# A change to a kernel

A Trainium2 kernel in raw Bass. Each change is traced through the code before it is run; then its result is given, and at the end why.

## The inputs

From the reference program:

~~~python
kernel_name = 'mk_adaln_ffn_d1_seqx_r4_637a3e'
_drawn_inputs = setup_inputs
def setup_inputs(seed: int=0):
    np.random.seed(seed)
    _w = jnp.asarray
    def _rec_inputs():
        import jax
        import jax.numpy as jnp
        _rk = jax.random.key(seed)
        x = -0.000125 + 0.9999 * jax.random.normal(jax.random.fold_in(_rk, 1), (32, 64, 256), jnp.float32)
        _lenS = 64 - jax.random.randint(jax.random.fold_in(_rk, 7), (32,), 0, max(1, 64 // 4) + 1, jnp.int32)
        _lenS2 = 64 - jax.random.randint(jax.random.fold_in(_rk, 8), (32,), 0, max(1, 64 // 4) + 1, jnp.int32)
        cond_1024 = jax.random.uniform(jax.random.fold_in(_rk, 11), (32, 256), jnp.float32, 0.0, 0.999927)
        return (x, cond_1024)
    x, cond_1024 = _rec_inputs()
    def _L0_cond_setup():
        import jax, jax.numpy as jnp
        import numpy as np
        DT = 0.001
        key = jax.random.key(seed)
        k1, k2 = jax.random.split(key)
        inputs = jax.random.normal(k1, (16, 512, 256), dtype=jnp.float32)
        initial_state = jax.random.uniform(k2, (16, 256), dtype=jnp.float32)
        return {'inputs': inputs, 'initial_state': initial_state}
    _L0_cond_all = _L0_cond_setup()
    _L0_cond_in = {k: v for k, v in _L0_cond_all.items() if k in ()}
    del _L0_cond_all
    def _L0_ffn_setup():
        import jax, jax.numpy as jnp
        import numpy as np
        HID, FFN, E, K = (256, 1024, 8, 2)
        CAP_FACTOR = 1.25
        key = jax.random.key(seed)
        k1, k2, k3, k4 = jax.random.split(key, 4)
        B, T = (4, 512)
        x = jax.random.normal(k1, (B, T, HID), dtype=jnp.float32)
        router_w = jax.random.normal(k2, (E, HID), dtype=jnp.float32) * 0.02
        w1 = jax.random.normal(k3, (E, HID, FFN), dtype=jnp.float32) * 0.02
        w2 = jax.random.normal(k4, (E, FFN, HID), dtype=jnp.float32) * 0.02
        return {'x': x, 'router_w': router_w, 'w1': w1, 'w2': w2}
    _L0_ffn_all = _L0_ffn_setup()
    _L0_ffn_in = {k: v for k, v in _L0_ffn_all.items() if k in ('router_w', 'w1', 'w2')}
    del _L0_ffn_all
    return {'x': x, 'cond_1024': cond_1024, 'L0_ffn_router_w': _L0_ffn_in['router_w'], 'L0_ffn_w1': _L0_ffn_in['w1'], 'L0_ffn_w2': _L0_ffn_in['w2']}
def setup_inputs(seed=0):
    import zlib
    import numpy as np
    out = dict(_drawn_inputs(seed))
    spreads = {}
    factors = {}
    for name, (base, spread) in spreads.items():
        noise = np.random.default_rng([zlib.crc32(name.encode()), seed]).standard_normal(out[name].shape)
        drawn = base * np.exp(spread * noise) if base else spread * noise
        out[name] = jnp.asarray(drawn.astype(out[name].dtype))
    for name, factor in factors.items():
        out[name] = (out[name] * factor).astype(out[name].dtype)
    return out
~~~

## The kernel

This version passes the check below. Parts that the changes do not touch are left out, as marked.

~~~python
from contextlib import ExitStack
import concourse.bass as bass
import numpy as np
from concourse import mybir
F32 = mybir.dt.float32
F32R = mybir.dt.float32r
BF16 = mybir.dt.bfloat16
I32 = mybir.dt.int32
U32 = mybir.dt.uint32
ALU = mybir.AluOpType
ACT = mybir.ActivationFunctionType
AX_X = mybir.AxisListType.X
P = 128
# ... lines 14 to 20 left out
def adaln_ffn_kernel(nc, x, cond, router_w, w1, w2, out):
    B, T, H = x.shape
    E, _, FFN = w1.shape
    N = B * T
    TILES = N // P
    BPT = P // T
    KC = H // P
# ... lines 28 to 30 left out
    ST = 2
    SLOTS = ST * P
    PAIRS = P
    HALF = PAIRS // 2
    EVENTS = P
    JM = 8
    D = E // 2
    MI = 3
    LIST = 2 * JM
    FINE = 2.0 ** -17
    X_MAX = RUN_MAX / (T * float(DT)) - 0.05
    WARM_START = 8
# ... lines 43 to 49 stand in the diff
    out_tiles = out.rearrange("(j h) t c -> (h t) j c", h=BPT)
    out_rows = out.rearrange("b t c -> (b t) c")
    x_in_rows = x.rearrange("b t c -> (b t) c")
    w1_rows = w1.rearrange("e h f -> (e h) f")
    with ExitStack() as ctx:
        def sb(name, shape, dt=F32):
            return ctx.enter_context(nc.sbuf_tensor(name, shape, dt))
        def psum(name, shape, dt=F32):
            return ctx.enter_context(nc.psum_tensor(name, shape, dt))
        def sem(name):
# ... lines 60 to 80 stand in the diff
        first_two = sb("first_two", [P, TOP_K * E])
        desc = sb("desc", [P, E])
        cond3 = sb("cond3", [3 * B, H])
        theta = sb("theta", [3 * B, H])
        theta_r = sb("theta_r", [3 * B, H])
        theta_mid = sb("theta_mid", [3 * B, H], BF16)
        theta3 = sb("theta3", [3 * B, H], BF16)
# ... lines 88 to 95 left out
        RING = 4
# ... lines 97 to 99 left out
        floors = sb("floors", [P, RING, 2, H], BF16)
        cum_r = sb("cum_r", [P, P], F32R)
        x_hi = sb("x_hi", [P, RING, 2, H], F32R)
        x_lo = sb("x_lo", [P, RING, 2, H], F32R)
        x_bound = sb("x_bound", [P, 1])
# ... lines 105 to 116 stand in the diff
        level = sb("level", [P, ST])
        picked_more = sb("picked_more", [P, ST, 2, LIST])
        info = sb("info", [P, ST, 2], BF16)
        lead = sb("lead", [P, ST])
        lead_cum = sb("lead_cum", [P, ST, P], BF16)
        lead_ones = sb("lead_ones", [P, P], BF16)
        spikes = sb("spikes", [P, ST, H], BF16)
        spikesT = sb("spikesT", [P, KC, SLOTS], BF16)
# ... lines 125 to 133 left out
        limit = sb("limit", [P, ST, TOP_K * E])
        limit_c = sb("limit_c", [P, ST, TOP_K * E])
# ... lines 136 to 142 stand in the diff
        gate1 = sb("gate1", [P, ST])
        gate2 = sb("gate2", [P, ST])
# ... lines 145 to 150 left out
        ev_info = sb("ev_info", [P, ST, E, MI], BF16)
        ev_lane = sb("ev_lane", [P, ST, E, EVENTS], BF16)
# ... lines 153 to 155 left out
        pair_map = sb("pair_map", [P, ST, E, HALF], BF16)
# ... lines 157 to 173 left out
        NV = 1 + 1 + 2 + 2 * ST * E + ST * TOP_K
        faults = sb("faults", [P, NV])
# ... lines 176 to 200 left out
        GQ = 4
        NQ = TILES // GQ
# ... lines 203 to 211 left out
        bank = [psum(f"bank{i}", [P, 512]) for i in range(8)]
        consts = sem("consts")
        masks = sem("masks")
# ... lines 215 to 221 left out
        vec = sem("vec")
        theta_set = sem("theta_set")
        theta_rest = sem("theta_rest")
# ... lines 225 to 230 left out
        zone_set = sem("zone_set")
        x_seen = sem("x_seen")
        cums = sem("cums")
        floored = sem("floored")
# ... lines 235 to 240 stand in the diff
        more_set = sem("more_set")
        lists_set = sem("lists_set")
        fetched = sem("fetched")
# ... lines 244 to 249 stand in the diff
        info_set = sem("info_set")
        lead_set = sem("lead_set")
        lead_mats = sem("lead_mats")
# ... lines 253 to 259 left out
        exps = sem("exps")
        chose = sem("chose")
# ... lines 262 to 268 stand in the diff
        info_set2 = sem("info_set2")
        mapped = sem("mapped")
# ... lines 271 to 309 left out
        h_act = sem("h_act")
        y_mm = sem("y_mm")
# ... lines 312 to 321 stand in the diff
        turned_ps = [bank[k][:, 0:KC * P].rearrange("p (k s) -> p k s", k=KC) for k in (1, 6)]
# ... lines 323 to 329 stand in the diff
        OUT = [bank[t][:, 0:H] for t in range(ST)]
        HID = [[bank[2], bank[3]], [bank[4], bank[5]]]
        Y = [bank[6][:, 0:H], bank[7][:, 0:H]]
        csum = bank[0][:, 0:KC * P].rearrange("p (k n) -> p k n", k=KC)
        logit = bank[1][:, 0:E]
        rank_ps = bank[2][:, 0:TOP_K * E]
        total_ps = bank[3][:, 0:TOP_K * E]
        def wait_floors(engine, g):
            if g in SIGN_GROUPS:
                engine.wait_ge(signed, SIGN_GROUPS.index(g) + 1)
# ... lines 340 to 373 left out
        def _(pool):
# ... lines 375 to 382 left out
            for i in range(3):
                g.affine_select(out=ident3[i * B:(i + 1) * B, :], in_=ident3[i * B:(i + 1) * B, :],
                                compare_op=ALU.not_equal, fill=1.0, base=0, pattern=[[-1, B]],
                                channel_multiplier=1).then_inc(masks, 1)
            pool.wait_ge(masks, 3)
            g.affine_select(out=cum_seq[:, :], in_=cum_seq[:, :], compare_op=ALU.is_ge, fill=0.0, base=0,
                            pattern=[[1, P]], channel_multiplier=-1).then_inc(consts, 1)
            pool.wait_ge(consts, 6)
            g.memset(cum_seq[0:T, T:P], 0.0).then_inc(masks, 1)
            g.affine_select(out=ident[:, :], in_=ident[:, :], compare_op=ALU.not_equal, fill=1.0, base=0,
                            pattern=[[-1, P]], channel_multiplier=1).then_inc(masks, 1)
            def numbers(out, pattern, base=0, step=0):
# ... lines 395 to 428 stand in the diff
            g.memset(first_two[:, :], 0.0).then_inc(consts, 1)
# ... lines 430 to 437 stand in the diff
            pool.wait_ge(far_set, 1)
            pool.wait_ge(rows_clear, 1)
            g.indirect_dma_start(
                out=x_rows[:, 0, :], out_offset=None, in_=x_in_rows[:, :],
# ... lines 442 to 448 stand in the diff
            def gather(d):
# ... lines 450 to 466 left out
            for t in range(ST):
                pool.wait_ge(out_set, t + 1)
                g.indirect_dma_start(
                    out=out_rows[:, :], out_offset=bass.IndirectOffsetOnAxis(ap=out_index[:, t:t + 1], axis=0),
# ... lines 471 to 477 stand in the diff
                for _ in range(n):
                    nc.tensor.matmul(bank[2][:, 0:4 * P], ones_b[:, :],
                                     ones_b[:, :].unsqueeze(1).to_broadcast([P, 4, P]), start=True, stop=True)
            def cumulate(g):
# ... lines 482 to 490 left out
                pe.wait_ge(theta_set, 2)
                for i in range(2):
                    j = 2 * g + i
                    mm = nc.tensor.matmul(CUM[g % 4][:, i * H:(i + 1) * H],
                                          spread[:, BPT * j:BPT * (j + 1), :].rearrange("k b t -> k (b t)"),
                                          theta3[:, :], start=False, stop=(i == 1))
                mm.then_inc(cums, 1)
            def weigh(g):
                wait_floors(pe, g)
# ... lines 500 to 506 stand in the diff
            keep_warm(WARM_START)
            pe.wait_ge(few_in, 16)
            pe.wait_ge(masks, 5)
# ... lines 510 to 535 stand in the diff
                nc.tensor.matmul(levels_ps[t], batch_of[B:2 * B, t * P:(t + 1) * P], levels[B:2 * B, :],
                                 start=True, stop=True).then_inc(level_rows, 1)
            pe.wait_ge(more_set, 2)
            for t in range(ST):
                mm = nc.tensor.matmul(more_ps[:, t, :, :], batch_of[0:B, t * P:(t + 1) * P], more_lists[:, :], start=True, stop=True)
# ... lines 541 to 547 stand in the diff
            pe.wait_ge(info_set, 1)
            nc.tensor.matmul(lead_ps[:, 0:1], cum_tile[:, :], info[:, 0, 1:2], start=True, stop=True)
            nc.tensor.matmul(lead_ps[:, 1:2], cum_tile[:, :], info[:, 1, 1:2], start=True, stop=False)
            nc.tensor.matmul(lead_ps[:, 1:2], ones_b[:, :], info[:, 0, 1:2], start=False, stop=True).then_inc(lead_counts, 1)
            pe.wait_ge(router3_set, 1)
            for t in range(ST):
                pe.wait_ge((spikesT_out, spikesT_out2)[t], 1)
                for i, k in ((i, k) for i in range(3) for k in range(KC)):
                    mm = nc.tensor.matmul(logit_s[:, t, :], spikesT[:, k, t * P:(t + 1) * P], router3[:, i, k, :],
                                          start=(i == 0 and k == 0), stop=(i == 2 and k == KC - 1))
            mm.then_inc(logits, 1)
            keep_warm(WARM_MID[3])
            pe.wait_ge(lead_mats, ST + 1)
            pe.wait_ge(chose, 1)
            for t in range(ST):
                mm = nc.tensor.matmul(rank_ps_s[:, t, :], lead_cum[:, t, :], chosen[:, t, :], start=True, stop=(t == 0))
# ... lines 564 to 584 stand in the diff
                if d == 0:
                    pe.wait_ge(channels_set, 1)
                    pe.wait_ge(pairs_set, 1)
                for e in (2 * d, 2 * d + 1):
                    pe.wait_ge(maps_set, e + 1)
                    for t in range(ST):
                        mm = nc.tensor.matmul(MAP[d], ev_lane[:, t, e, :], ev_info[:, t, e, :],
                                              start=(n == 0), stop=(n == 2 * ST - 1))
                        n += 1
                mm.then_inc(mapped, 1)
            def take_pairs():
                pe.wait_ge(info_set2, 1)
                pe.wait_ge(pairs_mapped, E)
                for d in range(D):
                    for side in range(2):
                        at = slice(side * HALF, (side + 1) * HALF)
                        for t in range(ST):
                            mm = nc.tensor.matmul(pair_ps[at, d, :], pair_map[:, t, 2 * d + side, :], pair_info[:, t, :, 2 * d + side],
# ... lines 603 to 662 left out
            with pe.If(pe.value_load(verdict[0:1, 0:1]) != P * NV):
# ... lines 664 to 682 left out
                with pe.Fori(0, E // 2) as pair:
                    for side in range(2):
                        with pe.Fori(0, NQ) as q:
                            step = (pair * 2 + side) * NQ + q
                            pe.wait_ge(w_in[side], pair * 32 + 32)
                            for f in range(FC):
# ... lines 689 to 692 left out
                                for k in range(KC):
                                    mm = nc.tensor.matmul(bank[f % 2][:, 0:GQ * P], g_w1[:, side, k, f * P:(f + 1) * P],
# ... lines 695 to 698 left out
                            pe.wait_ge(y_add, step * GQ + 1)
                            for s in range(GQ):
                                for f in range(FC):
                                    mm = nc.tensor.matmul(bank[2 + s][:, 0:H], g_h[:, f, s * P:(s + 1) * P], g_w2[:, side, f, :],
                                                          start=(f == 0), stop=(f == FC - 1))
                            mm.then_inc(y_mm, 1)
        @block.scalar
        def _(act):
# ... lines 707 to 709 left out
            def clear_got(d):
# ... lines 711 to 721 stand in the diff
                    act.wait_ge(cums, g - RING + 1)
                nc.scalar.activation(x_hi[:, g % RING, :, :].rearrange("p j c -> p (j c)"),
                                     x_sb[:, 2 * g:2 * g + 2, :].rearrange("p j c -> p (j c)"), ACT.Relu).then_inc(rates, 1)
            def sign_floors(g):
                act.wait_ge(cums, g + 1)
                if g >= RING:
                    act.wait_ge(weighed, g - RING + 1)
# ... lines 729 to 745 stand in the diff
                for half in range(2):
# ... lines 747 to 764 stand in the diff
            nc.scalar.activation(expo[:, :, :], shifted[:, :, :], ACT.Exp).then_inc(exps, 1)
# ... lines 766 to 769 left out
            nc.scalar.activation(x_over[:, :, :].rearrange("p j c -> p (j c)"), x_sb[:, :, :].rearrange("p j c -> p (j c)"),
                                 ACT.Relu, bias=x_bound[:, 0:1], accum_out=faults[:, 0:1]).then_inc(x_seen, 1)
            def round_y(d):
# ... lines 773 to 775 left out
                nc.scalar.copy(y_hi[:, d % 2, :], y[:, d % 2, :]).then_inc(y_hi_set, 1)
# ... lines 777 to 794 left out
        def _(dve):
            v = nc.vector
            steps = [0]
            def link(ins):
                steps[0] += 1
                ins.then_inc(vec, 1)
                dve.wait_ge(vec, steps[0])
            def loose(ins):
                steps[0] += 1
                ins.then_inc(vec, 1)
            v.memset(warm[:, 0:1], 0.0).then_inc(warm_set, 1)
            v.memset(zero1[:, :], 0.0).then_inc(warm_set, 1)
# ... lines 807 to 816 stand in the diff
            link(v.tensor_scalar(theta[:, :], cond3[:, :], -1.0, HALF_ULP, ALU.add, ALU.add))
            link(v.tensor_copy(theta3[:, :], theta[:, :]))
            steps[0] += 1
            v.tensor_tensor(theta_r[:, :], theta[:, :], theta3[:, :], ALU.subtract).then_inc(vec, 1)
            dve.wait_ge(vec, steps[0])
            v.tensor_copy(theta_mid[2 * B:, :], theta_r[2 * B:, :]).then_inc(theta_rest, 1)
            dve.wait_ge(theta_rest, 1)
            v.tensor_tensor(theta3[2 * B:, :], theta_r[2 * B:, :], theta_mid[2 * B:, :], ALU.subtract).then_inc(theta_set, 1)
# ... lines 825 to 836 left out
            for g in range(XG):
# ... lines 838 to 853 left out
                if g == 3:
                    loose(v.tensor_copy(router3[:, 1, :, :], router_r[:, :, :]))
                if g == 4:
                    v.tensor_tensor(router3[:, 2, :, :], router_r[:, :, :], router3[:, 1, :, :], ALU.subtract).then_inc(router3_set, 1)
# ... lines 858 to 890 stand in the diff
            link(v.tensor_scalar(unused[:, :], list_ps[:, :, 2 * LIST], 0.0, FAR, ALU.is_equal, ALU.mult))
            v.tensor_scalar(room_left[:, :], unused[:, :], -1.0, float(CAP + 1), ALU.mult, ALU.add).then_inc(inactive_set, 1)
# ... lines 893 to 895 left out
            dve.wait_ge(vec, steps[0])
            v.tensor_tensor(chosen[:, :, :].rearrange("p t (k e) -> p t k e", k=TOP_K),
                            logit_s.unsqueeze(2).to_broadcast([P, ST, TOP_K, E]),
                            best[:, :, 0:TOP_K].unsqueeze(3).to_broadcast([P, ST, TOP_K, E]), ALU.is_equal).then_inc(chose, 1)
            dve.wait_ge(limit_set, ST)
            dve.wait_ge(chose, 1)
            loose(v.tensor_tensor(limit_c[:, :, :], limit[:, :, :], chosen[:, :, :], ALU.mult))
            dve.wait_ge(ranked, 1)
            dve.wait_ge(vec, steps[0])
            link(v.tensor_tensor(kept[:, :, :], rank_ps_s, limit_c[:, :, :], ALU.is_lt))
# ... lines 906 to 917 stand in the diff
                link(v.tensor_copy(map_got[:, d, :], MAP[d]))
                v.scalar_tensor_tensor(w1_index[:, d:d + 1], map_got[:, d, 0:1], 2 * d * H - 1 + FAR, map_got[:, d, 1:2],
                                       ALU.add, ALU.add).then_inc(indexed, 1)
            def pair_events(d):
                v.tensor_scalar(ev_pair[:, d, :], slot1[:, 0:PAIRS], map_got[:, d, 2:3], None, ALU.is_equal).then_inc(map_out, 1)
            def take_y(d):
# ... lines 924 to 926 left out
                v.tensor_scalar(y[:, d % 2, :], Y[d % 2], pair_gate[:, d:d + 1], None, ALU.mult).then_inc(y_set, 1)
            def rest_y(d):
                dve.wait_ge(y_hi_set, d + 1)
                v.tensor_tensor(y_lo[:, d % 2, :], y[:, d % 2, :], y_hi[:, d % 2, :], ALU.subtract).then_inc(y_lo_set, 1)
            make_lanes(0)
            make_lanes(1)
# ... lines 933 to 939 stand in the diff
            make_lanes(4)
# ... lines 941 to 948 left out
            v.tensor_tensor(out_index[:, :], token_no[:, :], idle_rows[:, :], ALU.add).then_inc(index_set, 1)
# ... lines 950 to 960 left out
            dve.wait_ge(vec, steps[0])
            link(v.tensor_tensor(gates[:, :, :], gates_a[:, :, :], gates_b[:, :, :], ALU.add))
            link(v.tensor_copy(pair_info[:, :, 0, :], gates[:, :, :]))
            link(v.tensor_tensor(gates_r[:, :, :], gates[:, :, :], pair_info[:, :, 0, :], ALU.subtract))
            link(v.tensor_copy(pair_info[:, :, 1, :], gates_r[:, :, :]))
            loose(v.scalar_tensor_tensor(pair_info[:, :, 3, :], slot_no[:, :].unsqueeze(2).to_broadcast([P, ST, E]), 1.0,
                                         lead[:, :].unsqueeze(2).to_broadcast([P, ST, E]), ALU.add, ALU.mult))
# ... lines 968 to 974 stand in the diff
            link(v.tensor_copy(pairs[:, :, :], pair_ps))
            link(v.tensor_tensor(pair_a[:, :], pairs[:, :, 0], pairs[:, :, 1], ALU.add))
            link(v.tensor_tensor(pair_gate[:, :], pair_a[:, :], pairs[:, :, 2], ALU.add))
            take_y(0)
            for d in range(D):
                v.tensor_scalar(to_out[:, d, :], slot1[:, :], pairs[:, d, 3:4], None, ALU.is_equal).then_inc(paired, 1)
# ... lines 981 to 1035 left out
                    def link(ins):
                        done[0] += 1
                        ins.then_inc(g_vec, 1)
                        dve.wait_ge(g_vec, j * V + done[0])
# ... lines 1040 to 1116 left out
~~~

## The check

Each version is built for the chip and then run in the instruction-level simulator with its race detector on. The run must end, and the outputs must be finite and agree with the reference within bounds. A version can fail by a data race, a semaphore race, a deadlock, NaN or inf, wrong values, a read of memory that it has not written, or a refusal by the build. The simulator fills memory that was never written with NaN and refuses most reads of bytes that still belong to an earlier tile.

## Change 1, to the kernel above

~~~diff
--- before.py
+++ after.py
@@ -43,7 +43,7 @@
     WARM = (3, 3, 3, 3)
     WARM_MID = (2, 2, 2, 1, 1, 2)
     XG = TILES // 2
-    SIGN_GROUPS = (1, 3, 5)
+    SIGN_GROUPS = (1, 3, 5, 6)
     PLAIN_GROUPS = tuple(g for g in range(XG) if g not in SIGN_GROUPS)
     GW = 2 * H
     x_tiles = x.rearrange("(j h) t c -> (h t) j c", h=BPT)
@@ -60,21 +60,21 @@
             return ctx.enter_context(nc.semaphore(name))
         cum_seq = sb("cum_seq", [P, P])
         cum_tile = sb("cum_tile", [P, P], BF16)
-        zone = sb("zone", [P, 3 * B - 2], BF16)
-        zone_half = sb("zone_half", [P, 3 * B - 2], BF16)
-        half_tri = sb("half_tri", [2 * B, 2, 2 * B])
-        slot_from = sb("slot_from", [2 * B, SLOTS])
-        slot_to = sb("slot_to", [2 * B, SLOTS])
+        zone = sb("zone", [P, P + B - 2], BF16)
+        zone_half = sb("zone_half", [P, P + B - 2], BF16)
+        tri = sb("tri", [2 * B, 2, 2, B])
+        head_row = sb("head_row", [1, P], BF16)
+        slot_neg = sb("slot_neg", [P, ST])
         channel_row = sb("channel_row", [1, H], BF16)
         fine_row = sb("fine_row", [1, H], BF16)
         middle_row = sb("middle_row", [1, H], BF16)
-        list_no = sb("list_no", [B, LIST])
-        below = sb("below", [P, 1])
+        list_no = sb("list_no", [2 * B, LIST])
         above = sb("above", [P, 1])
         ones_b = sb("ones_b", [P, P], BF16)
         odd_from = sb("odd_from", [P, 2 * E], BF16)
         ident = sb("ident", [P, P])
         ident_b = sb("ident_b", [P, P], BF16)
+        none_b = sb("none_b", [P, E], BF16)
         ident3 = sb("ident3", [3 * B, B], BF16)
         slot1 = sb("slot1", [P, SLOTS], BF16)
         slot_no = sb("slot_no", [P, ST])
@@ -105,12 +105,14 @@
         x_over = sb("x_over", [P, TILES, H], BF16)
         found = sb("found", [B, LIST])
         rest = sb("rest", [B, H])
-        lists = sb("lists", [B, 2 * LIST + 1], BF16)
+        lists = sb("lists", [2 * B, 2 * LIST + 1], BF16)
         more_lists = sb("more_lists", [B, 2 * LIST], BF16)
         signs = sb("signs", [2 * B, H], BF16)
         events = sb("events", [2 * B, 1])
         levels = sb("levels", [2 * B, H], BF16)
+        offset = sb("offset", [2 * B, 1])
         from_slot = sb("from_slot", [2 * B, SLOTS], BF16)
+        apart = sb("apart", [P, H], BF16)
         batch_of = sb("batch_of", [2 * B, SLOTS], BF16)
         own = sb("own", [P, ST, LIST])
         picked = sb("picked", [P, ST, LIST + 1])
@@ -136,7 +138,7 @@
         ties = sb("ties", [P, ST, TOP_K])
         kept = sb("kept", [P, ST, TOP_K * E])
         routed = sb("routed", [P, ST, E], BF16)
-        placed_at = sb("placed_at", [P, ST, 2, E])
+        event_at = sb("event_at", [P, ST, E])
         places = sb("places", [P, ST, 2 * E])
         top_sum = sb("top_sum", [P, ST])
         top_inv = sb("top_inv", [P, ST])
@@ -235,6 +237,8 @@
         signed = sem("signed")
         weighed = sem("weighed")
         events_set = sem("events_set")
+        window_set = sem("window_set")
+        positions_set = sem("positions_set")
         levels_set = sem("levels_set")
         offsets = sem("offsets")
         counts_set = sem("counts_set")
@@ -244,6 +248,9 @@
         fetched_more = sem("fetched_more")
         level_rows = sem("level_rows")
         spiked = sem("spiked")
+        spiked2 = sem("spiked2")
+        level_set = sem("level_set")
+        apart_set = sem("apart_set")
         turned_s = sem("turned_s")
         spikesT_out = sem("spikesT_out")
         spikesT_out2 = sem("spikesT_out2")
@@ -262,7 +269,7 @@
         ranked = sem("ranked")
         routes = sem("routes")
         placed = sem("placed")
-        placed_set = sem("placed_set")
+        placed2 = sem("placed2")
         channels_set = sem("channels_set")
         pairs_set = sem("pairs_set")
         maps_set = sem("maps_set")
@@ -312,10 +319,11 @@
         y_add = sem("y_add")
         out_done = sem("out_done")
         CUM = [bank[i] for i in (0, 1, 2, 6)]
-        q2_ps = bank[3][0:2 * B, 0:H]
+        q4_ps = bank[3][:, 0:H]
         q_ps = bank[3][0:B, 0:H]
         q_act_ps = bank[3][B:2 * B, 0:H]
-        offset_ps = bank[4][0:2 * B, 0:2]
+        offset_ps = bank[4][0:2 * B, 0:1]
+        end_ps = bank[4][0:2 * B, 1:2]
         list_ps = bank[5][:, 64:64 + ST * (2 * LIST + 1)].rearrange("p (t i) -> p t i", t=ST)
         more_ps = bank[7][:, 32:32 + ST * 2 * LIST].rearrange("p (t q i) -> p t q i", t=ST, q=2)
         levels_ps = [bank[k][:, 0:H] for k in (0, 3)]
@@ -323,7 +331,8 @@
         lead_ps = bank[3][:, 0:ST]
         logit_s = bank[7][:, 0:ST * E].rearrange("p (t e) -> p t e", t=ST)
         rank_ps_s = bank[5][:, 0:ST * 2 * E].rearrange("p (t e) -> p t e", t=ST)
-        place_ps = bank[4][:, 128:128 + ST * 2 * E].rearrange("p (t e) -> p t e", t=ST)
+        pair_place_ps = bank[4][:, 128:128 + ST * E].rearrange("p (t e) -> p t e", t=ST)
+        event_place_ps = bank[5][:, 160:160 + ST * E].rearrange("p (t e) -> p t e", t=ST)
         pair_ps = bank[0][:, 32:32 + PI * D].rearrange("p (d i) -> p d i", d=D)
         verdict_ps = bank[6][0:1, 0:1]
         MAP = [bank[i][:, 0:MI] for i in (0, 1, 6, 7)]
@@ -395,34 +404,31 @@
                 return g.iota(out, pattern, base=base, channel_multiplier=step,
                               allow_small_or_imprecise_dtypes=True)
             numbers(channel_row[:, :], [[1, H]]).then_inc(consts, 1)
-            g.memset(below[:, :], -0.5).then_inc(masks, 1)
             g.memset(above[:, :], 2.0 ** -60).then_inc(masks, 1)
             pool.wait_ge(consts, 7)
             g.tensor_scalar(fine_row[:, :], channel_row[:, :], FINE, 0.0, ALU.mult, ALU.add).then_inc(masks, 1)
             g.memset(middle_row[:, :], float(T // 2)).then_inc(masks, 1)
-            g.memset(half_tri[:, :, :], 0.5).then_inc(consts, 1)
+            g.memset(tri[:, 0, :, :], -1.0).then_inc(consts, 1)
+            g.memset(tri[:, 1, :, :], 1.0).then_inc(consts, 1)
             numbers(slot1[:, :], [[1, SLOTS]], 1).then_inc(slot1_set, 1)
-            numbers(list_no[:, :], [[1, LIST]], 0, H // 2).then_inc(masks, 1)
-            numbers(lists[:, 2 * LIST:2 * LIST + 1], [[0, 1]], T, T).then_inc(masks, 1)
-            g.memset(more_lists[:, LIST:LIST + 1], 1.0).then_inc(masks, 1)
-            g.memset(picked[:, :, LIST:LIST + 1], 1.0).then_inc(masks, 1)
-            pool.wait_ge(consts, 8)
+            numbers(list_no[:, :], [[-1, LIST]]).then_inc(masks, 1)
+            numbers(slot_neg[:, :], [[-P, ST]], step=-1).then_inc(masks, 1)
+            g.memset(lists[:, :], 0.0).then_inc(consts, 1)
+            pool.wait_ge(consts, 10)
+            numbers(lists[0:B, 2 * LIST:2 * LIST + 1], [[0, 1]], T, T).then_inc(masks, 1)
+            pool.wait_ge(masks, 11)
+            for i in range(2):
+                g.affine_select(out=tri[B:2 * B, i, :, :], in_=tri[B:2 * B, i, :, :], compare_op=ALU.is_ge, fill=0.0,
+                                base=i - 1, pattern=[[0, 2], [1, B]], channel_multiplier=-1).then_inc(masks, 1)
             pool.wait_ge(masks, 13)
-            for i in range(2):
-                g.affine_select(out=half_tri[B:2 * B, i, :].rearrange("p (u b) -> p u b", u=2),
-                                in_=half_tri[B:2 * B, i, :].rearrange("p (u b) -> p u b", u=2), compare_op=ALU.is_ge, fill=0.0,
-                                base=i - 1, pattern=[[0, 2], [1, B]], channel_multiplier=-1).then_inc(masks, 1)
-            for u in range(2):
-                at = slice(u * B, (u + 1) * B)
-                numbers(slot_from[at, :], [[1, SLOTS]], 1, -(H // 2)).then_inc(masks, 1)
-                numbers(slot_to[at, :], [[1, SLOTS]], 1 - H // 2, -(H // 2)).then_inc(masks, 1)
-            pool.wait_ge(masks, 19)
             g.affine_select(out=cum_tile[:, :], in_=cum_tile[:, :], compare_op=ALU.is_ge, fill=0.0, base=0,
                             pattern=[[1, P]], channel_multiplier=-1).then_inc(masks, 1)
             g.affine_select(out=ident_b[:, :], in_=ident_b[:, :], compare_op=ALU.not_equal, fill=1.0, base=0,
                             pattern=[[-1, P]], channel_multiplier=1).then_inc(masks, 1)
             g.memset(odd_from[:, :], 0.0).then_inc(consts, 1)
             g.memset(x_bound[:, :], -X_MAX).then_inc(masks, 1)
+            g.memset(more_lists[:, LIST:LIST + 1], 1.0).then_inc(masks, 1)
+            g.memset(picked[:, :, LIST:LIST + 1], 1.0).then_inc(masks, 1)
             numbers(far_index[:, :], [[0, 1]], N).then_inc(far_set, 1)
             numbers(slot_no[:, :], [[P, ST]], step=1).then_inc(masks, 1)
             numbers(desc[:, :], [[-1, E]], E).then_inc(masks, 1)
@@ -430,8 +436,8 @@
             g.memset(faults[:, 1:4], 0.0).then_inc(masks, 1)
             g.memset(ev_info[:, :, 0:E:2, 1], -FAR).then_inc(masks, 1)
             g.memset(ev_info[:, :, 1:E:2, 1], float(H) - FAR).then_inc(masks, 1)
-            pool.wait_ge(consts, 10)
-            g.memset(odd_from[:, 1:E:2], HALF / P / 2).then_inc(masks, 1)
+            pool.wait_ge(consts, 12)
+            g.memset(odd_from[:, 1:E:2], HALF / P).then_inc(masks, 1)
             g.memset(first_two[:, 0:1], 1.0).then_inc(masks, 1)
             g.memset(first_two[:, E + 1:E + 2], 1.0).then_inc(masks, 1)
             g.memset(x_rows[:, :, :], 0.0).then_inc(rows_clear, 1)
@@ -442,7 +448,11 @@
                 in_offset=bass.IndirectOffsetOnAxis(ap=far_index[:, 0:1], axis=0),
                 bounds_check=N - 1, oob_is_err=False, compute_op=ALU.bypass).then_inc(far_in, 16)
             pool.wait_ge(counts_set, 1)
-            g.tensor_tensor(more_lists[:, 0:LIST], found[:, :], lists[:, 0:LIST], ALU.subtract).then_inc(more_set, 1)
+            g.tensor_tensor(more_lists[:, 0:LIST], found[:, :], lists[0:B, 0:LIST], ALU.subtract).then_inc(more_set, 1)
+            pool.wait_ge(lead_set, 1)
+            for t in range(ST):
+                g.tensor_scalar(lead_cum[:, t, :], cum_tile[:, :], lead[:, t:t + 1], None, ALU.mult).then_inc(lead_mats, 1)
+            g.tensor_scalar(lead_ones[:, :], ones_b[:, :], lead[:, 0:1], None, ALU.mult).then_inc(lead_mats, 1)
             pool.wait_ge(info_set, 1)
             g.tensor_scalar(ev_info[:, :, :, 0], info[:, :, 0].unsqueeze(2).to_broadcast([P, ST, E]), 1.0 / FINE, 1.0,
                             ALU.mult, ALU.add).then_inc(channels_set, 1)
@@ -471,7 +481,7 @@
                     in_=ffn_out[:, t, :], in_offset=None, bounds_check=N - 1, oob_is_err=False,
                     compute_op=ALU.bypass).then_inc(added, 16)
             pool.wait_ge(added, 16 * ST)
-        MASKS = 30
+        MASKS = 26
         @block.tensor
         def _(pe):
             def keep_warm(n):
@@ -500,7 +510,7 @@
                 part = zone_half if g in SIGN_GROUPS else zone
                 for i in range(2):
                     at = B - 2 - BPT * (2 * g + i)
-                    mm = nc.tensor.matmul(q2_ps, part[:, at:at + 2 * B], floors[:, g % RING, i, :],
+                    mm = nc.tensor.matmul(q4_ps, part[:, at:at + P], floors[:, g % RING, i, :],
                                           start=False, stop=(g == XG - 1 and i == 1))
                 mm.then_inc(weighed, 1)
             pe.wait_ge(ones_set, 1)
@@ -510,26 +520,27 @@
             for k in range(KC):
                 mm = nc.tensor.transpose(bank[5][:, k * E:(k + 1) * E], router_rows[:, k * P:(k + 1) * P], ident[0:E, 0:E])
             mm.then_inc(router_t, 1)
-            keep_warm(3)
+            keep_warm(5)
             for g in range(XG):
                 cumulate(g)
                 if g == 0:
-                    pe.wait_ge(masks, MASKS)
-                    pe.wait_ge(zone_set, 2 * BPT)
-                    nc.tensor.matmul(q2_ps, ones_b[0:1, 0:2 * B], fine_row[:, :], start=True, stop=False)
-                    nc.tensor.matmul(q2_ps, ones_b[0:1, 0:2 * B], middle_row[:, :], start=False, stop=False)
+                    pe.wait_ge(masks, 8)
+                    pe.wait_ge(zone_set, 2 * BPT + 1)
+                    nc.tensor.matmul(q4_ps, head_row[:, :], fine_row[:, :], start=True, stop=False)
+                    nc.tensor.matmul(q4_ps, ones_b[0:1, :], middle_row[:, :], start=False, stop=False)
                 if g:
                     weigh(g - 1)
             weigh(XG - 1)
             keep_warm(WARM_MID[0])
+            pe.wait_ge(masks, MASKS)
             pe.wait_ge(events_set, 1)
-            for i in range(2):
-                mm = nc.tensor.matmul(offset_ps[:, i:i + 1], half_tri[B:2 * B, i, :], events[B:2 * B, :], start=True, stop=True)
-            mm.then_inc(offsets, 1)
+            for i, at in enumerate((offset_ps, end_ps)):
+                nc.tensor.matmul(at, tri[B:2 * B, i, :, :], events[B:2 * B, :], start=True, stop=True).then_inc(offsets, 1)
             keep_warm(WARM_MID[1])
+            pe.wait_ge(positions_set, 1)
             pe.wait_ge(lists_set, 1)
             for t in range(ST):
-                mm = nc.tensor.matmul(list_ps[:, t, :], batch_of[0:B, t * P:(t + 1) * P], lists[:, :], start=True, stop=True)
+                mm = nc.tensor.matmul(list_ps[:, t, :], batch_of[:, t * P:(t + 1) * P], lists[:, :], start=True, stop=True)
             mm.then_inc(fetched, 1)
             pe.wait_ge(levels_set, 1)
             for t in range(ST):
@@ -541,7 +552,7 @@
             mm.then_inc(fetched_more, 1)
             keep_warm(WARM_MID[2])
             for t in range(ST):
-                pe.wait_ge(spiked, t + 1)
+                pe.wait_ge((spiked, spiked2)[t], 1)
                 for k in range(KC):
                     mm = nc.tensor.matmul(turned_ps[t][:, k, :], spikes[:, t, k * P:(k + 1) * P], ident_b[:, :], start=True, stop=True)
                 mm.then_inc(turned_s, 1)
@@ -564,21 +575,22 @@
                 if t:
                     mm = nc.tensor.matmul(rank_ps_s[:, t, :], lead_ones[:, :], chosen[:, 0, :], start=False, stop=True)
             mm.then_inc(ranked, 1)
-            nc.tensor.matmul(place_ps[:, 0, :], ones_b[:, :], odd_from[:, :], start=True, stop=False)
             keep_warm(WARM_MID[4])
             pe.wait_ge(routes, 1)
             for t in range(ST):
+                nc.tensor.matmul(event_place_ps[:, t, :], cum_tile[:, :], routed[:, t, :], start=True, stop=False)
+                for u in range(ST):
+                    nc.tensor.matmul(event_place_ps[:, t, 1:E:2], ones_b[:, :], routed[:, u, 0:E:2],
+                                     start=False, stop=False, skip_group_check=True)
+                mm = nc.tensor.matmul(event_place_ps[:, t, :], ones_b[:, :], routed[:, 0, :] if t else none_b[:, :],
+                                      start=False, stop=True)
+            mm.then_inc(placed, 1)
+            for t in range(ST):
+                nc.tensor.matmul(pair_place_ps[:, t, :], ones_b[:, :], odd_from[:, 0:E], start=True, stop=False)
                 if t:
-                    nc.tensor.matmul(place_ps[:, t, :], ones_b[:, :], odd_from[:, :], start=True, stop=False)
-                    nc.tensor.matmul(place_ps[:, t, 0:E], lead_ones[:, :], routed[:, 0, :], start=False, stop=False, skip_group_check=True)
-                    nc.tensor.matmul(place_ps[:, t, E:2 * E], ones_b[:, :], routed[:, 0, :], start=False, stop=False, skip_group_check=True)
-                for u in range(ST):
-                    nc.tensor.matmul(place_ps[:, t, E + 1::2], ones_b[:, :], routed[:, u, 0:E:2],
-                                     start=False, stop=False, skip_group_check=True)
-                nc.tensor.matmul(place_ps[:, t, 0:E], lead_cum[:, t, :], routed[:, t, :], start=False, stop=False, skip_group_check=True)
-                nc.tensor.matmul(place_ps[:, t, E:2 * E], cum_tile[:, :], routed[:, t, :], start=False, stop=False, skip_group_check=True)
-                mm = nc.tensor.matmul(place_ps[:, t, :], ones_b[:, :], odd_from[:, :], start=False, stop=True)
-            mm.then_inc(placed, 1)
+                    nc.tensor.matmul(pair_place_ps[:, t, :], lead_ones[:, :], routed[:, 0, :], start=False, stop=False)
+                mm = nc.tensor.matmul(pair_place_ps[:, t, :], lead_cum[:, t, :], routed[:, t, :], start=False, stop=True)
+            mm.then_inc(placed2, 1)
             keep_warm(WARM_MID[5])
             def make_map(d):
                 n = 0
@@ -711,11 +723,9 @@
                 nc.scalar.copy(w1_got[:, d, :], zero1[:, 0:1].to_broadcast([P, FFN])).then_inc(cleared, 1)
             act.wait_ge(warm_set, 2)
             clear_got(0)
-            clear_got(1)
-            act.wait_ge(theta_rest, 1)
-            nc.scalar.copy(theta3[B:2 * B, :], theta_r[B:2 * B, :]).then_inc(theta_set, 1)
             act.wait_ge(masks, 5)
             nc.scalar.copy(cum_r[:, :], cum_seq[:, :]).then_inc(cum_r_set, 1)
+            clear_got(1)
             def take_rates(g):
                 act.wait_ge(x_in[g], 16)
                 if g >= RING:
@@ -729,17 +739,23 @@
                 nc.scalar.activation(floors[:, g % RING, :, :].rearrange("p j c -> p (j c)"), CUM[g % 4][:, 0:GW],
                                      ACT.Sign, bias=above[:, 0:1]).then_inc(signed, 1)
             take_rates(0)
+            act.wait_ge(theta_rest, 1)
+            nc.scalar.copy(theta3[B:2 * B, :], theta_r[B:2 * B, :]).then_inc(theta_set, 1)
             take_rates(1)
-            act.wait_ge(masks, MASKS)
+            act.wait_ge(masks, 6)
             for g in range(2, XG):
                 take_rates(g)
                 if g - 1 in SIGN_GROUPS:
                     sign_floors(g - 1)
             nc.scalar.activation(warm[:, 1:2], warm[:, 0:1], ACT.Exp).then_inc(warmed, 1)
             act.wait_ge(weighed, XG)
-            nc.scalar.activation(signs[B:2 * B, :], q_act_ps, ACT.Sign, bias=below[B:2 * B, 0:1],
+            nc.scalar.activation(signs[B:2 * B, :], q_act_ps, ACT.Sign,
                                  accum_out=events[B:2 * B, 0:1]).then_inc(events_set, 1)
             nc.scalar.activation(levels[B:2 * B, :], q_act_ps, ACT.Copy, bias=1.0).then_inc(levels_set, 1)
+            act.wait_ge(masks, MASKS)
+            act.wait_ge(window_set, 1)
+            nc.scalar.activation(lists[B:2 * B, LIST:2 * LIST], list_no[B:2 * B, :], ACT.Identity,
+                                 bias=offset[B:2 * B, :]).then_inc(positions_set, 1)
             def gelu(d):
                 if d >= 2:
                     act.wait_ge(y_ready, d - 1)
@@ -747,18 +763,17 @@
                     act.wait_ge(h_ready, 2 * d + half + 1)
                     nc.scalar.activation(hT[:, d % 2, half * CH:(half + 1) * CH, :].rearrange("p f n -> p (f n)"),
                                          HID[d % 2][half][:, 0:CH * PAIRS], ACT.Gelu, scale=SPIKE).then_inc(h_done, 1)
-            act.wait_ge(turned_s, 1)
-            nc.scalar.copy(spikesT[:, :, 0:P], turned_ps[0]).then_inc(spikesT_out, 1)
-            act.wait_ge(lead_set, 1)
-            for t in range(ST):
-                nc.scalar.activation(lead_cum[:, t, :], cum_tile[:, :], ACT.Copy, scale=lead[:, t:t + 1]).then_inc(lead_mats, 1)
-            nc.scalar.activation(lead_ones[:, :], ones_b[:, :], ACT.Copy, scale=lead[:, 0:1]).then_inc(lead_mats, 1)
+            act.wait_ge(level_rows, ST)
+            act.wait_ge(level_set, 1)
+            nc.scalar.activation(apart[:, :], levels_ps[1], ACT.Square, scale=-1.0, bias=level[:, 1:2]).then_inc(apart_set, 1)
+            act.wait_ge(apart_set, 1)
+            nc.scalar.activation(spikes[:, 1, :], apart[:, :], ACT.Relu, scale=-1.0, bias=1.0).then_inc(spiked2, 1)
+            act.wait_ge(turned_s, ST)
+            nc.scalar.copy(spikesT[:, :, P:2 * P], turned_ps[1]).then_inc(spikesT_out2, 1)
             act.wait_ge(inactive_set, 2)
             for t in range(ST):
                 nc.scalar.activation(limit[:, t, :], first_two[:, :], ACT.Identity, scale=inactive[:, t:t + 1],
                                      bias=room_left[:, t:t + 1]).then_inc(limit_set, 1)
-            act.wait_ge(placed_set, 1)
-            nc.scalar.copy(ev_info[:, :, :, 2], placed_at[:, :, 0, :]).then_inc(pairs_set, 1)
             clear_got(2)
             clear_got(3)
             act.wait_ge(shift_set, 1)
@@ -807,10 +822,13 @@
             loose(v.memset(carry_f[:, :], 1.0))
             loose(v.memset(zone[:, :], 0.0))
             loose(v.memset(zone_half[:, :], 0.0))
+            loose(v.memset(head_row[:, :], 0.0))
             dve.wait_ge(vec, steps[0])
             for row, col in ((0, B - 2), (T, B - 1)):
                 v.memset(zone[row:row + T, col:col + B + 1:B], 1.0).then_inc(zone_set, 1)
                 v.memset(zone_half[row:row + T, col:col + B + 1:B], 0.5).then_inc(zone_set, 1)
+            v.memset(head_row[:, 0:B], 1.0).then_inc(zone_set, 1)
+            loose(v.memset(none_b[:, :], 0.0))
             dve.wait_ge(masks, 3)
             loose(v.tensor_scalar(spread[:, :, :], ident3[:, :].unsqueeze(2).to_broadcast([3 * B, B, T]), SPIKE, None, ALU.mult))
             dve.wait_ge(small_in, 3 * 16)
@@ -858,33 +876,33 @@
             dve.wait_ge(weighed, XG)
             link(v.max(found[:, 0:JM], q_ps))
             link(v.match_replace(rest[:, :], found[:, 0:JM], q_ps, -1.0))
+            dve.wait_ge(masks, MASKS)
+            dve.wait_ge(offsets, 2)
+            v.tensor_copy(offset[:, :], offset_ps).then_inc(window_set, 1)
+            v.tensor_scalar(from_slot[:, :], slot1[0:2 * B, :], offset_ps, 0.0, ALU.add, ALU.is_gt).then_inc(window_set, 1)
             link(v.max(found[:, JM:LIST], rest[:, :]))
-            v.tensor_copy(lists[:, 0:LIST], found[:, :]).then_inc(counts_set, 1)
-            dve.wait_ge(masks, MASKS)
+            v.tensor_copy(lists[0:B, 0:LIST], found[:, :]).then_inc(counts_set, 1)
+            dve.wait_ge(window_set, 2)
+            v.scalar_tensor_tensor(batch_of[:, :], slot1[0:2 * B, :], end_ps, from_slot[:, :], ALU.is_le, ALU.mult).then_inc(lists_set, 1)
+            loose(v.tensor_scalar(faults[0:B, 2:3], end_ps[0:B, :], -float(SLOTS), None, ALU.add))
             dve.wait_ge(counts_set, 1)
-            v.tensor_tensor(more_lists[:, LIST + 1:2 * LIST], lists[:, 1:LIST], lists[:, 0:LIST - 1], ALU.is_lt).then_inc(more_set, 1)
-            dve.wait_ge(offsets, 1)
-            link(v.tensor_scalar(from_slot[:, :], slot_from[:, :], offset_ps[:, 0:1], None, ALU.is_gt))
-            v.tensor_scalar(lists[:, LIST:2 * LIST], list_no[:, :], offset_ps[0:B, 0:1], None, ALU.add)
-            v.scalar_tensor_tensor(batch_of[:, :], slot_to[:, :], offset_ps[:, 1:2], from_slot[:, :], ALU.is_le, ALU.mult).then_inc(lists_set, 1)
-            loose(v.tensor_tensor(faults[0:B, 2:3], offset_ps[0:B, 1:2], slot_to[0:B, SLOTS - 1:SLOTS], ALU.subtract))
-            loose(v.tensor_scalar(faults[B:2 * B, 3:4], events[B:2 * B, 0:1], 0.5, float(H // 2 - LIST), ALU.mult, ALU.add))
+            v.tensor_tensor(more_lists[:, LIST + 1:2 * LIST], lists[0:B, 1:LIST], lists[0:B, 0:LIST - 1], ALU.is_lt).then_inc(more_set, 1)
             dve.wait_ge(fetched, 1)
-            link(v.tensor_tensor(own[:, :, :], list_ps[:, :, LIST:2 * LIST], slot_no[:, :].unsqueeze(2).to_broadcast([P, ST, LIST]),
+            link(v.tensor_tensor(own[:, :, :], list_ps[:, :, LIST:2 * LIST], slot_neg[:, :].unsqueeze(2).to_broadcast([P, ST, LIST]),
                                  ALU.is_equal))
             link(v.tensor_tensor(picked[:, :, 0:LIST], list_ps[:, :, 0:LIST], own[:, :, :], ALU.mult))
-            link(v.tensor_reduce(level[:, :], picked[:, :, :], AX_X, ALU.add))
-            for t in range(ST):
-                dve.wait_ge(level_rows, t + 1)
-                v.tensor_scalar(spikes[:, t, :], levels_ps[t], level[:, t:t + 1], None, ALU.is_equal).then_inc(spiked, 1)
+            v.tensor_reduce(level[:, :], picked[:, :, :], AX_X, ALU.add).then_inc(level_set, 1)
+            dve.wait_ge(level_set, 1)
+            dve.wait_ge(level_rows, 1)
+            v.tensor_scalar(spikes[:, 0, :], levels_ps[0], level[:, 0:1], None, ALU.is_equal).then_inc(spiked, 1)
             dve.wait_ge(fetched_more, 1)
             link(v.tensor_tensor(picked_more[:, :, :, :], more_ps, own[:, :, :].unsqueeze(2).to_broadcast([P, ST, 2, LIST]), ALU.mult))
             with nc.allow_low_precision("one term of a row is not zero, and it has at most eight bits"):
                 v.tensor_reduce(info[:, :, :], picked_more[:, :, :, :], AX_X, ALU.add).then_inc(info_set, 1)
-            dve.wait_ge(turned_s, ST)
-            v.tensor_copy(spikesT[:, :, P:2 * P], turned_ps[1]).then_inc(spikesT_out2, 1)
             dve.wait_ge(info_set, 1)
             v.tensor_copy(lead[:, :], info[:, :, 1]).then_inc(lead_set, 1)
+            dve.wait_ge(turned_s, 1)
+            v.tensor_copy(spikesT[:, :, 0:P], turned_ps[0]).then_inc(spikesT_out, 1)
             link(v.scalar_tensor_tensor(token_no[:, :], list_ps[:, :, 2 * LIST], 1.0, level[:, :], ALU.add, ALU.subtract))
             dve.wait_ge(lead_counts, 1)
             v.scalar_tensor_tensor(inactive[:, :], lead_ps, -1.0, token_no[:, :], ALU.add, ALU.subtract).then_inc(inactive_set, 1)
@@ -906,12 +924,14 @@
             v.tensor_tensor(routed[:, :, :], kept[:, :, 0:E], kept[:, :, E:2 * E], ALU.add).then_inc(routes, 1)
             dve.wait_ge(placed, 1)
             dve.wait_ge(routes, 1)
-            v.tensor_tensor(placed_at[:, :, :, :], place_ps.rearrange("p t (q e) -> p t q e", q=2),
-                            routed[:, :, :].unsqueeze(2).to_broadcast([P, ST, 2, E]), ALU.mult).then_inc(placed_set, 1)
-            dve.wait_ge(placed_set, 1)
+            loose(v.tensor_tensor(event_at[:, :, :], event_place_ps, routed[:, :, :], ALU.mult))
+            at_events = steps[0]
+            dve.wait_ge(placed2, 1)
+            v.tensor_tensor(ev_info[:, :, :, 2], pair_place_ps, routed[:, :, :], ALU.mult).then_inc(pairs_set, 1)
+            dve.wait_ge(vec, at_events)
             def make_lanes(e):
                 for t in range(ST):
-                    ins = v.tensor_scalar(ev_lane[:, t, e, :], slot1[:, 0:EVENTS], placed_at[:, t, 1, e:e + 1], None, ALU.is_equal)
+                    ins = v.tensor_scalar(ev_lane[:, t, e, :], slot1[:, 0:EVENTS], event_at[:, t, e:e + 1], None, ALU.is_equal)
                 ins.then_inc(maps_set, 1)
             def make_index(d):
                 dve.wait_ge(mapped, d + 1)
@@ -933,7 +953,9 @@
             make_lanes(2)
             make_index(0)
             make_lanes(3)
-            loose(v.tensor_copy(places[:, :, :], place_ps))
+            loose(v.tensor_copy(places[:, :, 0:E], pair_place_ps))
+            loose(v.tensor_copy(places[:, :, E:2 * E], event_place_ps))
+            loose(v.tensor_scalar(faults[B:2 * B, 3:4], events[B:2 * B, 0:1], -float(LIST), None, ALU.add))
             v.tensor_tensor(shifted[:, :, :], best[:, :, 0:TOP_K], best[:, :, 0].unsqueeze(2).to_broadcast([P, ST, TOP_K]),
                             ALU.subtract).then_inc(shift_set, 1)
             pair_events(0)
@@ -968,7 +990,7 @@
             v.tensor_tensor(pair_info[:, :, 2, :], gates_r[:, :, :], pair_info[:, :, 1, :], ALU.subtract).then_inc(info_set2, 1)
             for e in range(E):
                 for t in range(ST):
-                    ins = v.tensor_scalar(pair_map[:, t, e, :], slot1[:, e % 2 * HALF:(e % 2 + 1) * HALF], placed_at[:, t, 0, e:e + 1],
+                    ins = v.tensor_scalar(pair_map[:, t, e, :], slot1[:, e % 2 * HALF:(e % 2 + 1) * HALF], ev_info[:, t, e, 2:3],
                                           None, ALU.is_equal)
                 ins.then_inc(pairs_mapped, 1)
             dve.wait_ge(pair_mm, 1)
~~~

### Trace

1. Hunks in order.
- `SIGN_GROUPS` gains 6, so group 6 moves from DVE to ACT floors.
- `zone`/`zone_half` widen from 94 to 158 columns. New: `tri`, `head_row`, `slot_neg`, `none_b`, `offset`, `apart`, `event_at`. `lists`/`list_no` take 2B rows. `below`, `slot_from`, `slot_to`, `placed_at` go.
- New semaphores `window_set`, `positions_set`, `spiked2`, `level_set`, `apart_set`, `placed2`; `placed_set` goes.
- PSUM: `q4_ps` bank 3, `offset_ps`/`end_ps` bank 4, `pair_place_ps` bank 4, `event_place_ps` bank 5 columns 160:176.
- Pool: constants reordered, MASKS 30 to 26, `lead_cum`/`lead_ones` built here.
- PE: 128-column weigh, split place matmuls, new waits.
- ACT: shorter masks wait, list positions, second spike tile, second `spikesT` copy.
- DVE: window, lists, level and places rewritten.

2. Pool counts. `masks`: 5 after `ident`, `above` 6, `fine_row` 7, `middle_row` 8, `list_no` 9, `slot_neg` 10, `lists` column 11 (wait 11), `tri` selects 13 (wait 13), `cum_tile` 14, `ident_b` 15, `x_bound` 16, `more_lists` 17, `picked` 18, `slot_no` 19, `desc` 20, `faults` 21, `ev_info` 23, `odd_from` 24, `first_two` 26. That equals MASKS. `consts`: 7, then `tri` 9, `lists` 10 (wait 10), `odd_from` 11, `first_two` 12 (wait 12). All waits can be met. PE's 8 covers `fine_row` and `middle_row`; ACT's 6 covers `above`.

3. Weigh. `at` runs 30, 28, ... 0; `at+P` is at most 158, the width. Ones stand in columns 30, 62 (row 0) and 31, 63 (row T). At `at`=30 they feed outputs 0, 32 and 1, 33; at `at`=0, outputs 30, 62 and 31, 63. Outputs 64 to 127 get only the middle constant. `zone_set` reaches 4+1=5, as waited, and `head_row` is zeroed before its ones by `dve.wait_ge(vec, steps[0])`.

4. Does group 6 get its sign in time? `g - 1 in SIGN_GROUPS` holds at g=7. ACT waits `cums` 7 and `weighed` 3; ring slot 2 held group 2, whose weigh gives 3. PE's `cumulate(7)` needs rates that ACT issues before `sign_floors(6)`, and `weigh(6)` follows. No cycle. `keep_warm(WARM_MID[0])` overwrites bank 2, group 6's CUM bank, only after `weigh(6)` has waited for `signed`. DVE's share of the loop is in lines left out; `PLAIN_GROUPS` is derived from the same tuple.

5. Moving the ACT `theta3` copy behind `take_rates(0)` makes it wait for `x_in[0]`, and it now also stands behind `act.wait_ge(masks, 5)`; PE still waits `theta_set` 2.

6. Event count. `head_row` gives the fine term to rows 0:B only, so rows B:2B hold bare counts. Sign of zero is 0 and of a positive count 1, so the accumulated `events` is the count c. The old value was 2c-256, and the old fault 0.5*(2c-256)+112 = c-16, equal to the new `events - LIST`.

7. `tri`: the select keeps where i-1+b-p >= 0. For i=0 it keeps -1 for p<b, giving -start; for i=1 it keeps +1 for p<=b, giving end. The stationary operand `tri[B:2*B, i, :, :]` is a [32,2,32] view, 64 contiguous columns, for a 64-row output. Whether the builder accepts a three-dimensional stationary view is not shown; the hardware pattern is a plain contiguous run. Both fp32 matmuls start their own group and finish in one instruction, so the second clearing bits in bank 4 loses no data.

8. Window. `from_slot`: s+1-start > 0 means s >= start. `batch_of`: s+1 <= end means s < end. `slot1` holds 1 to 256, exact in BF16. `window_set` 2 precedes the read of `from_slot`. ACT waits 1, met by the `offset` copy, issued first on DVE, a strict FIFO engine by the Trainium skill's PSUM page. The new fault is end-256, and the old one reduces to the same (end-128(b+1) minus 128-128b).

9. Positions. Rows B:2B hold -i-start in BF16, columns 0:LIST of those rows stay 0, and rows 0:B hold 0 in LIST:2*LIST. The K=64 product therefore adds count and position without mixing. Could rounding alias a slot? Integers to 256 are exact, while slots end at 255; larger ones round to 256 or above. `slot_neg` is -(128t+p), so exactly one entry matches for a used slot of a batch with at most `LIST` events. PE waits both `positions_set` and `lists_set`; the `lists[0:B, 0:LIST]` copy comes before `batch_of` on the same FIFO. Pool's memset of `lists` is covered by MASKS waits on DVE and ACT.

10. Second spike tile. ACT computes (level-L)^2, integers rounded to BF16 but never from >=1 to below 1, then Relu(1-x): 1 on equality, else 0. An unused slot has level 1 and L 0, giving 0. `apart_set` orders the two. The float `bias=1.0` here is on Relu; other printed code uses a float bias only with Copy. This stays a small build uncertainty.

11. Is bank 3 overwritten under ACT? `lead_ps` is in bank 3, where ACT reads `levels_ps[1]`. PE writes `lead_ps` only after its t=1 trip has waited `spiked2`, which follows `apart_set`. DVE reads bank 0 for tile 0 meanwhile, then banks 7 and 1; ACT reads bank 6 after `turned_s` 2. PE's write of levels into bank 3 follows `lists_set` and `levels_set`, hence both engines' q reads. No collision.

12. Cycles. PE offsets -> DVE window -> ACT positions -> PE lists and levels -> DVE `level` -> ACT `spiked2` -> PE turned -> ACT copy -> limits. `more_set` needs pool and DVE before any later wait of theirs. Pool then waits `lead_set`, which DVE reaches from `fetched_more`, independent of pool's later work. The chain is acyclic.

13. Pool's lead matrices read `cum_tile`, its own earlier write. `counts_set` comes from DVE after `dve.wait_ge(masks, MASKS)`, so that write is complete. SBUF operands only. `lead_ones` reads `ones_b`, whose writer is left out.

14. Places. Event group: full start, odd columns for u=0,1, full stop with `none_b` or `routed[:, 0, :]`; the t=1 start clears bits only after t=0 is finished. Columns 160:176 miss `list_ps` (64:130) and the ranks (0:32). `kept` has read the ranks under `link` before `routes`. `none_b` is written before later vec waits that precede `routes`. Pair group: `odd_from` is 0.5 times 128 = 64 = HALF, formerly two halves of it. DVE reads bank 5 after `placed` while PE writes bank 4, and reads bank 4 only after `placed2`.

15. `ev_info[...,2]` is now DVE's own write and a BF16 pointer scalar in `pair_map`. The Trainium skill's page on DVE scalar operands says such an operand is read at its own dtype. The same rounding reached ev_info before, and valid places are small integers. The read is ordered through `pairs_set`, PE's `mapped`, and the wait in `make_index`. `event_at` is ordered by `dve.wait_ge(vec, at_events)`.

16. `places` copies read banks 4 and 5, which are also HID[1]. `make_index(1)` stands behind these copies in DVE's program, and its `link` waits for them before `indexed`. The hidden-layer matmuls are left out, but weights for d=1 need that index.

17. The riskiest new access is ACT's read of `levels_ps[1]` in bank 3 against `lead_ps`, closed by `pe.wait_ge((spiked, spiked2)[t], 1)`. Counts, values and banks all hold; what remains is builder acceptance of the `tri` view and the Relu bias. The forecast is a pass.

Verdict before the run: it passes the check (chance of passing: 83 in 100).

### Result

The version passed the check. It also gave the right result on a Trainium2 chip.

## Why change 1 passed

A near version failed with a data race:

~~~text
PsumBankConflict: PSUM bank conflict (core 0): PE WRITE(bank5) and the earlier DVE READ(bank5) both use PSUM bank 5, partitions 0-31, and nothing orders them: the earlier instruction is DVE instruction #44 and engine PE is only synchronized with DVE instructions through #43.
Prior Instruction I-1159 : DVE TensorScalarPtr out=[dt.float32@faults_set+2:[[40, 32], [1, 1]]] in=[dt.float32@bank5_set:[[512, 32], [1, 1]], -256] op0=AluOpType.add reverse0=False op1=AluOpType.bypass reverse1=False apply_transpose=False is_tensor_scalar_addr=False is_scalar_tensor_tensor=False is_tensor_tensor_scan=False negate_second_output=False  update:S[vec]++1
[cut]
~~~

From that version to this one:

~~~diff
--- before.py
+++ after.py
@@ -324,5 +324,5 @@
         q_act_ps = bank[3][B:2 * B, 0:H]
         offset_ps = bank[4][0:2 * B, 0:1]
-        end_ps = bank[5][0:2 * B, 0:1]
+        end_ps = bank[4][0:2 * B, 1:2]
         list_ps = bank[5][:, 64:64 + ST * (2 * LIST + 1)].rearrange("p (t i) -> p t i", t=ST)
         more_ps = bank[7][:, 32:32 + ST * 2 * LIST].rearrange("p (t q i) -> p t q i", t=ST, q=2)
@@ -521,5 +521,5 @@
                 mm = nc.tensor.transpose(bank[5][:, k * E:(k + 1) * E], router_rows[:, k * P:(k + 1) * P], ident[0:E, 0:E])
             mm.then_inc(router_t, 1)
-            keep_warm(3)
+            keep_warm(5)
             for g in range(XG):
                 cumulate(g)
~~~

The easiest place to break is the DVE read of `end_ps` that follows the release of PE. `batch_of` increments `lists_set`. The next DVE instruction, `loose(v.tensor_scalar(faults[0:B, 2:3], end_ps[0:B, :], ...))`, still reads that PSUM bank. `pe.wait_ge(lists_set, 1)` does not cover it, and PE then writes `list_ps` in bank 5.

`end_ps = bank[4][0:2 * B, 1:2]` keeps the read out of bank 5. PE's next printed write to bank 4 is `pair_place_ps`, behind `pe.wait_ge(routes, 1)`. Before `routes`, DVE passes `link(...)` waits on `vec`, which count the loose read's increment.

The near version had `end_ps` in bank 5. Its message names DVE I-1159, #44, reading bank 5 with -256 into `faults`, and PE synchronized only through #43. #43 is likely `batch_of`, and the PE write likely the `list_ps` matmul, since the message does not name either.

The rule that separate columns of one bank still conflict comes from the message and from the Trainium skill's PSUM page, which counts bank and 32-partition quadrant. The `keep_warm` edit orders nothing here.

The trace in hindsight. The forecast was right. The deciding access was passed over, though: step 8 recounts the new fault as end-256 but never asks which bank its loose read holds after `lists_set`. Step 17 ranks bank 3 as riskiest, and its "Counts, values and banks all hold" had no check of `end_ps` behind it. Step 11's closing of bank 3 by `spiked2` is sound.

The result settles step 7's doubt about the `tri` view and step 10's about `bias=1.0` with Relu: both build and give right values. Step 4 leaned on the left-out DVE floor loop, step 13 on the left-out writer of `ones_b`, and step 16 on left-out hidden-layer matmuls.

To carry over. When a small matmul result is given a PSUM bank, list every read of it, including side reads for fault checks issued after the semaphore that releases PE, and check that PE's next write to that bank waits for the last read's own increment or for something later that covers it.
